# A change to a kernel

A Trainium2 kernel in raw Bass. Each change is traced through the code before it is run; then its result is given, and at the end why.

## The inputs

From the reference program:

~~~python
kernel_name = 'mk_adj_resnorm_d4_adj_r2_85d72c'
~~~

The reference program's inputs, by name, type and shape:

~~~text
x: float32 [8, 1024, 128]
adj: float32 [1024, 1024]
L0_gnn_g_w: float32 [257]
L0_gnn_g_b: float32 []
L0_gnn_weight: float32 [128, 128]
L0_gnn_bias: float32 [128]
L1_gnn_w: float32 [128, 128]
L1_gnn_a_src: float32 [128]
L1_gnn_a_dst: float32 [128]
L2_gnn_Theta1: float32 [640, 128]
L2_gnn_bias: float32 [128]
L3_gnn_weight_1: float32 [128, 128, 7]
~~~

## The kernel

This version passes the check below. Parts that the changes do not touch are left out, as marked.

~~~python
from contextlib import ExitStack
import concourse.bass as bass
from concourse import mybir
ALU = mybir.AluOpType
ACT = mybir.ActivationFunctionType
F32 = mybir.dt.float32
F32R = mybir.dt.float32r
BF16 = mybir.dt.bfloat16
U8 = mybir.dt.uint8
P = 128
S = 2
Q4 = 4
# ... lines 13 to 30 left out
):
    B, N, D = x.shape
    NB = N // P
# ... lines 34 to 51 left out
    with ctx:
# ... lines 53 to 68 left out
        r5, r5r = twice("r5", 2 * N)
        h_ext = sb("h_ext", [P, S, NB, D + 1])
        ident = sb("ident", [P, P])
        eps_t = sb("eps_t", [P, NB])
        half_t = sb("half_t", [P, NB])
        minus_t = sb("minus_t", [P, NB])
        w0 = sb("w0", [P, D + 2])
        w1 = sb("w1", [P, D + 2])
        a_sd = sb("a_sd", [P, 2])
        w_r = sb("w_r", [P, 1])
        gb = sb("gb", [P, 1])
        g_i = sb("g_i", [P, 1])
        bias0 = sb("bias0", [P, D])
        bias2 = sb("bias2", [P, D])
        w2 = sb("w2", [P, 3, D])
        w3 = sb("w3", [P, 4, D])
        s_j = sb("s_j", [P, NB, S, 1])
# ... lines 86 to 96 stand in the diff
        e_d8 = sb("e_d8", [P, B, NB])
        top = sb("top", [P, NB])
        z_t = sb("z_t", [P, NB])
        m_t = sb("m_t", [P, NB])
        shift = sb("shift", [P, B, 2, NB])
        r_den = sb("r_den", [P, NB])
        stats = sb("stats", [P, 2, Q4, 6])
        stats1 = sb("stats1", [P, NB, 6])
        mv0 = sb("mv0", [P, NB, S, 2])
        mv1 = sb("mv1", [P, S, NB, 2])
        mv2 = sb("mv2", [P, NB, S, 2])
        mv3 = sb("mv3", [P, 2, Q4, 2])
        var_e = sb("var_e", [P, NB])
        neg_m = sb("neg_m", [P, NB])
        rs0 = sb("rs0", [P, NB, S])
        nm0 = sb("nm0", [P, NB, S])
        rs1 = sb("rs1", [P, S, NB])
# ... lines 114 to 117 left out
        RING = 5
        ring = ctx.enter_context(nc.psum_tensor("ring", [P, RING, 512], F32))
        att = ctx.enter_context(nc.psum_tensor("att", [P, 3, 512], F32))
        GROUPS = [(0, 3), (3, 3), (6, 2)]
        TILES = 4
        def pair_of(p):
            return xq[p // 2][:, :, 2 * (p % 2):2 * (p % 2) + 2, :]
# ... lines 125 to 163 left out
        assert sum(SQ_MAXIMA) == 4 * NB
        place, kinds = {}, []
        def unit(kind, *name):
            place[name] = len(kinds)
            kinds.append(kind)
        def unit_x(p, s):
            for half in range(2):
                unit("a", "x", p, s, half)
        def unit_v(p):
            for s in range(S):
                for g in range(3):
                    unit("d", "v", p, s, g)
        def unit_at(ib):
            for half in range(2):
                unit("d", "at", ib, half)
        def unit_turn(p, s):
            for half in range(2):
                unit("a", "turn", p, s, half)
        def unit_head(p, s):
            for g in range(3):
                unit("a", "head", p, s, g)
        for s in range(S):
# ... lines 186 to 194 stand in the diff
        unit("d", "row", 0, 0)
        unit("d", "row", 0, 1)
        for ib in range(2, NB):
            if ib + 1 < NB:
                unit_at(ib + 1)
            unit("d", "row", 0, ib)
            if ib >= NB - 3 and ib < NB - 1:
# ... lines 202 to 208 stand in the diff
            for ib in range(2, NB):
                unit("d", "row", p, ib)
                if ib == 2:
                    if p == PAIRS - 1:
                        unit("a", "shift", 1)
                    unit_turn(p - 1, 0)
                if ib == 3:
                    unit_head(p - 1, 0)
                if ib == 4:
                    unit("a", "dst", S * p - S)
                    unit_turn(p - 1, 1)
                    if p + 1 < PAIRS:
                        unit_x(p + 1, 0)
                if ib == 5:
                    unit_head(p - 1, 1)
                    if p + 1 < PAIRS:
                        unit_x(p + 1, 1)
                    if p > 1:
                        unit("a", "shift", S * p - 2 * S)
                if ib == 6:
                    unit("a", "dst", S * p - S + 1)
        for u in range(2 * NB):
            unit("d", "sq", u)
            if u == 0:
                unit("a", "shift", 3)
# ... lines 234 to 237 left out
            if u == 2:
                unit("a", "dst", B - 2)
                unit_head(PAIRS - 1, 1)
            if u == 3:
                unit("a", "dst", B - 1)
            if u in SQ_SHIFT:
                unit("a", "shift", SQ_SHIFT[u])
        for p in range(PAIRS):
            for t in range(NB // 2):
                unit("a", "t", p, t)
            for ib in range(NB):
                unit("d", "y", p, ib)
            if p == 0:
                unit("a", "shift", B - 1)
            for hop in range(2):
                for ib in range(NB):
                    unit("d", "h", p, hop, ib)
        for p in range(PAIRS):
            for half in range(2):
                for s in range(S):
                    unit("a", "ut", p, half, s)
                    if half == 0 and s == 0:
                        for t in range(NB // 2):
                            unit("a", "t3", p, t)
            for ib in range(NB):
                unit("d", "z", p, ib)
        for q in range(QUADS):
            for ib in range(NB):
                unit("d", "f", q, ib)
        order = [kinds[:u + 1].count(kinds[u]) for u in range(len(kinds))]
# ... lines 268 to 276 left out
        made = sem("made")
# ... lines 278 to 285 left out
        unit_ready = sem("unit_ready")
        freed = {"a": sem("freed_by_scalar"), "d": sem("freed_by_vector")}
# ... lines 288 to 293 left out
        dst_out = [sem(f"dst_out{b}") for b in range(B)]
# ... lines 295 to 329 left out
        def v_view(bank, n):
            return ring[:, bank, 0:n * (D + 2)].rearrange("p (k c) -> p k c", c=D + 2)
        @block.sync
        def _(sp):
            def load_x(p):
                for s in range(S):
                    sp.dma_start(pair_of(p)[:, :, s, :], x_v[S * p + s]).then_inc(x_in[p], 16)
            def keep_h(b):
                sp.wait_ge(freed["a"], order[place["head", b // S, b % S, 2]])
                sp.dma_start(h_kept[b], h_stage).then_inc(h_saved[b], 16)
            def dst_to_row(b):
                sp.wait_ge(freed["a"], order[place["dst", b]])
                sp.dma_start(dst_row[b].rearrange("(ib p) -> ib p", p=P), dst_t[0:NB, b % S, :]).then_inc(dst_out[b], 16)
            def spread_dst(b):
                sp.wait_ge(dst_out[b], 16)
# ... lines 345 to 349 left out
            def shift_to_row(b):
                sp.wait_ge(freed["a"], order[place["shift", b]])
                sp.dma_start(shift_row[b].rearrange("(k ib p) -> (k ib) p", p=P, k=2),
                             shift_t[0:2 * NB, b % S, :]).then_inc(shift_out[b], 16)
# ... lines 354 to 369 left out
            sp.wait_ge(unit_ready, place["row", 0, NB - 1] + 1)
# ... lines 371 to 379 left out
            sp.wait_ge(unit_ready, place["row", 1, NB - 1] + 1)
# ... lines 381 to 410 left out
            for ib in range(NB):
                sp.wait_ge(unit_ready, place["h", PAIRS - 1, 1, ib] + 1)
# ... lines 413 to 416 left out
            for ib in range(NB):
                sp.wait_ge(unit_ready, place["ut", PAIRS - 1, ib // 4, S - 1] + 1)
# ... lines 419 to 429 left out
        def _(pe):
            begun = [0]
            def bank(*name):
                u = place[name]
                if u >= RING:
                    pe.wait_ge(freed[kinds[u - RING]], order[u - RING])
                return u % RING
            def ready(ins, *name):
                assert begun[0] == place[name], (name, begun[0])
                begun[0] += 1
                ins.then_inc(unit_ready, 1)
            def transposes_x(p, s):
                if s == 0:
                    pe.wait_ge(x_in[p], 32)
                for half in range(2):
                    b = bank("x", p, s, half)
                    for k in range(4):
                        last = nc.tensor.transpose(ring[:, b, k * P:(k + 1) * P],
                                                   pair_of(p)[:, half * 4 + k, s, :], ident[:])
                    ready(last, "x", p, s, half)
            def transposes_adj(ib):
                pe.wait_ge(adj_in[ib], 16)
                for half in range(2):
                    b = bank("at", ib, half)
                    for k in range(4):
                        jb = half * 4 + k
                        last = nc.tensor.transpose(ring[:, b, k * P:(k + 1) * P],
                                                   staged(ib)[:, jb * P:(jb + 1) * P], ident[:])
                    ready(last, "at", ib, half)
            def values(p):
                for s in range(S):
                    pe.wait_ge(freed["a"], order[place["x", p, s, 1]])
                    for g, (b0, n) in enumerate(GROUPS):
                        b = bank("v", p, s, g)
                        for k in range(n):
# ... lines 465 to 489 stand in the diff
                if p == 0:
# ... lines 491 to 496 stand in the diff
                                         start=(jb == 0 and n == 0), stop=False)
# ... lines 498 to 504 stand in the diff
                ready(last, "row", p, ib)
            def turn(p, s):
                for half in range(2):
                    pe.wait_ge(norm0_done, 2 * p + half + 1)
                    b = bank("turn", p, s, half)
                    for k in range(4):
                        last = nc.tensor.transpose(ring[:, b, k * P:(k + 1) * P],
                                                   pair_of(p)[:, half * 4 + k, s, :], ident[:])
                    ready(last, "turn", p, s, half)
            def heads(p, s):
                pe.wait_ge(freed["a"], order[place["turn", p, s, 1]])
                for g, (b0, n) in enumerate(GROUPS):
                    b = bank("head", p, s, g)
                    for k in range(n):
                        last = nc.tensor.matmul(v_view(b, n)[:, k, :], x_th[:, (b0 + k) * P:(b0 + k + 1) * P],
                                                w1[:], start=True, stop=True)
                    ready(last, "head", p, s, g)
            def turn_dst(b):
                pe.wait_ge(freed["a"], order[place["head", b // S, b % S, 2]])
                u = bank("dst", b)
                ready(nc.tensor.transpose(ring[0:NB, u, 0:P], e_sd[:, b, :, 1], ident[:]), "dst", b)
            def turn_shift(b):
                pe.wait_ge(shift_ready, b + 1)
                u = bank("shift", b)
                ready(nc.tensor.transpose(ring[0:2 * NB, u, 0:P], shift[:, b, :, :].rearrange("p k n -> p (k n)"), ident[:]),
# ... lines 530 to 543 left out
            def square(u):
# ... lines 545 to 547 left out
                b = bank("sq", u)
# ... lines 549 to 554 left out
                ready(last, "sq", u)
# ... lines 556 to 560 left out
            def cheb_transposes(p):
                pe.wait_ge(norm1_done, S * p + S)
                for t in range(NB // 2):
                    b = bank("t", p, t)
                    for k in range(2):
                        for s in range(S):
                            last = nc.tensor.transpose(ring[:, b, (k * S + s) * P:(k * S + s + 1) * P],
                                                       pair_of(p)[:, 2 * t + k, s, :], ident[:])
                    ready(last, "t", p, t)
            def cheb_first(p, ib):
                if p == 0 and ib == 0:
                    pe.wait_ge(w2_ready, 1)
                pe.wait_ge(freed["a"], order[place["t", p, ib // 2]])
                b = bank("y", p, ib)
                ready(times_w(b, ib, w2[:, 0, :], True), "y", p, ib)
            def cheb_row(p, hop, ib):
                if p == 0 and hop == 0:
                    pe.wait_ge(a_lo_done, ib + 1)
                b = bank("h", p, hop, ib)
                for jb in range(NB):
                    if ib == 0:
                        before = place["y", p, jb] if hop == 0 else place["h", p, 0, jb]
                        pe.wait_ge(freed["d"], order[before])
# ... lines 584 to 586 left out
                ready(times_w(b, ib, w2[:, hop + 1, :], False), "h", p, hop, ib)
            def conv_transposes(p):
                pe.wait_ge(norm2_done, 2 * p + 2)
                for t in range(NB // 2):
                    b = bank("t3", p, t)
                    for k in range(2):
                        for s in range(S):
                            last = nc.tensor.transpose(ring[:, b, (k * S + s) * P:(k * S + s + 1) * P],
                                                       pair_of(p)[:, 2 * t + k, s, :], ident[:])
                    ready(last, "t3", p, t)
            def conv_hop(p, half, s):
# ... lines 598 to 602 left out
                b = bank("ut", p, half, s)
# ... lines 604 to 608 left out
                ready(last, "ut", p, half, s)
            def conv_products(p, ib):
                if ib == 0:
                    pe.wait_ge(freed["a"], order[place["ut", p, 1, S - 1]])
                b = bank("z", p, ib)
# ... lines 614 to 619 left out
                ready(last, "z", p, ib)
            def conv_last(q, ib):
                if q == 0:
                    pe.wait_ge(at_in[ib], 64)
                b = bank("f", q, ib)
                for jb in range(NB):
                    if ib == 0:
                        pe.wait_ge(freed["d"], order[place["z", 2 * q + 1, jb]])
                    for n, (a, lo) in enumerate(((at_hi, 0), (at_hi, 1), (at_lo, 0))):
                        last = nc.tensor.matmul(ring[:, b, :], a[:, jb, ib * P:(ib + 1) * P],
                                                zq(q, lo)[:, jb, :, :].rearrange("p s d -> p (s d)"),
                                                start=(jb == 0 and n == 0), stop=(jb == NB - 1 and n == 2))
                ready(last, "f", q, ib)
            pe.wait_ge(made, 1)
            for s in range(S):
                transposes_x(0, s)
            pe.wait_ge(w_in, 16 * 7)
# ... lines 637 to 649 stand in the diff
            relation_mix(0, 1)
            for ib in range(2, NB):
                if ib + 1 < NB:
                    transposes_adj(ib + 1)
                relation_hop(0, ib)
                relation_mix(0, ib)
                if ib >= NB - 3 and ib < NB - 1:
# ... lines 657 to 666 stand in the diff
                    relation_hop(p, ib)
                    relation_mix(p, ib)
                    if ib == 2:
                        if p == PAIRS - 1:
                            turn_shift(1)
                        turn(p - 1, 0)
                    if ib == 3:
                        if p == 1:
                            pe.wait_ge(wsd_done, 1)
                        heads(p - 1, 0)
                    if ib == 4:
                        turn_dst(S * p - S)
                        turn(p - 1, 1)
                        if p + 1 < PAIRS:
                            transposes_x(p + 1, 0)
                    if ib == 5:
                        heads(p - 1, 1)
                        if p + 1 < PAIRS:
# ... lines 685 to 740 left out
        def _(act):
            def copy_x(p, s):
                if p == 1 and s == 0:
                    act.wait_ge(mask_made, NB // 2 + 2)
                for half in range(2):
                    u = place["x", p, s, half]
                    act.wait_ge(unit_ready, u + 1)
                    nc.scalar.activation(x_t0(p)[:, s, half * HALF:(half + 1) * HALF], ring[:, u % RING, :], ACT.Copy,
                                         accum_out=x_sum[:, s, half:half + 1]).then_inc(freed["a"], 1)
            def value_high(p):
                for s in range(S):
                    for g, (b0, n) in enumerate(GROUPS):
                        u = place["v", p, s, g]
                        act.wait_ge(unit_ready, u + 1)
                        nc.scalar.activation(v_hi[:, b0:b0 + n, s, :], v_view(u % RING, n)[:, :, 0:D], ACT.Copy,
                                             scale=w_r[:, 0:1]).then_inc(v_hi_done, 1)
            def copy_small(to, n, *name):
                u = place[name]
                act.wait_ge(unit_ready, u + 1)
# ... lines 760 to 768 stand in the diff
                    act.wait_ge(unit_ready, u + 1)
                    nc.scalar.activation(at_hi[:, 4 * half:4 * half + 4, ib * P:(ib + 1) * P],
                                         ring[:, u % RING, :].rearrange("p (k c) -> p k c", k=4),
                                         ACT.Copy).then_inc(hi_done, 1)
            def norm0(p, half):
                act.wait_ge(nm0_ready, 2 * p + half + 1)
                for ib in range(4 * half, 4 * half + 4):
                    for s in range(S):
                        blk = pair_of(p)[:, ib, s, :]
                        last = nc.scalar.activation(blk, blk, ACT.Identity, bias=nm0[:, ib, s:s + 1],
                                                    scale=rs0[:, ib, s:s + 1])
                last.then_inc(norm0_done, 1)
            def copy_turn(p, s):
                if p == 0 and s == 0:
                    act.wait_ge(mask_made, NB)
                for half in range(2):
                    u = place["turn", p, s, half]
                    act.wait_ge(unit_ready, u + 1)
                    nc.scalar.activation(x_th[:, half * HALF:(half + 1) * HALF], ring[:, u % RING, :],
                                         ACT.Copy).then_inc(freed["a"], 1)
            def copy_heads(p, s):
# ... lines 790 to 792 left out
                for g, (b0, n) in enumerate(GROUPS):
                    u = place["head", p, s, g]
                    act.wait_ge(unit_ready, u + 1)
                    src = v_view(u % RING, n)
                    to = h_ext[:, s, b0:b0 + n, 0:D] if p == 0 else h_stage[:, b0:b0 + n, :]
                    nc.scalar.activation(to, src[:, :, 0:D], ACT.Copy)
                    nc.scalar.activation(e_sd[:, b, b0:b0 + n, :], src[:, :, D:D + 2], ACT.Copy).then_inc(freed["a"], 1)
            def copy_dst(b):
                u = place["dst", b]
                if b >= S:
                    act.wait_ge(dst_out[b - S], 16)
                act.wait_ge(unit_ready, u + 1)
                nc.scalar.activation(dst_t[0:NB, b % S, :], ring[0:NB, u % RING, 0:P], ACT.Copy).then_inc(freed["a"], 1)
            def copy_shift(b):
# ... lines 807 to 809 left out
                act.wait_ge(unit_ready, u + 1)
                nc.scalar.activation(shift_t[0:2 * NB, b % S, :], ring[0:2 * NB, u % RING, 0:P],
                                     ACT.Copy).then_inc(freed["a"], 1)
# ... lines 813 to 816 left out
            def norm1(b):
                p, s = b // S, b % S
                act.wait_ge(nm1_ready, b + 1)
                for ib in range(NB):
                    blk = pair_of(p)[:, ib, s, :]
# ... lines 822 to 824 left out
            def block_high(jb):
                act.wait_ge(block_ready[jb % 2], 16 * (jb // 2 + 1))
                nc.scalar.activation(block_hi(jb), block_in(jb), ACT.Copy).then_inc(block_hi_done, 1)
            def square_high(u):
                if u >= 2:
                    act.wait_ge(sq_saved[u % 2], 32 * (u // 2))
                act.wait_ge(unit_ready, place["sq", u] + 1)
                nc.scalar.activation(square_out(u, 0), ring[:, place["sq", u] % RING, :],
                                     ACT.Copy).then_inc(sq_hi_done, 1)
            def plain_high(n):
# ... lines 835 to 837 left out
                nc.scalar.activation(at_hi[:, :, n * P:(n + 1) * P], at_lo_plain[:, :, n * P:(n + 1) * P],
                                     ACT.Copy).then_inc(a_hi_done, 1)
            def copy_t(kind, p, t):
                u = place[kind, p, t]
                act.wait_ge(unit_ready, u + 1)
                nc.scalar.activation(x_t[:, 2 * t:2 * t + 2, :, :].rearrange("p k s d -> p (k s d)"),
                                     ring[:, u % RING, :], ACT.Copy).then_inc(freed["a"], 1)
            def high(p, k, ib):
# ... lines 846 to 851 left out
                act.wait_ge(unit_ready, u + 1)
                nc.scalar.activation(z(k, 0)[:, ib, :], ring[:, u % RING, 0:S * D], ACT.Copy).then_inc(z_hi_done, 1)
            def norm2(p, half):
                act.wait_ge(nm2_ready, 2 * p + half + 1)
                for ib in range(4 * half, 4 * half + 4):
                    for s in range(S):
                        blk = pair_of(p)[:, ib, s, :]
# ... lines 859 to 861 left out
            def x_high(p):
                if p == 0:
                    act.wait_ge(masked, NB * B)
                else:
                    act.wait_ge(unit_ready, place["ut", p - 1, 1, S - 1] + 1)
                nc.scalar.activation(x_split(0), pair_of(p), ACT.Copy).then_inc(x_hi_done, 1)
            def copy_u(p, half, s):
                u = place["ut", p, half, s]
                act.wait_ge(unit_ready, u + 1)
                nc.scalar.activation(u_t[:, s, half * HALF:(half + 1) * HALF], ring[:, u % RING, :],
                                     ACT.Copy).then_inc(freed["a"], 1)
            def conv_high(p, ib):
                u = place["z", p, ib]
                act.wait_ge(unit_ready, u + 1)
                nc.scalar.activation(zq(p // 2, 0)[:, ib, 2 * (p % 2):2 * (p % 2) + 2, :],
                                     ring[:, u % RING, :].rearrange("p (s c) -> p s c", s=S)[:, :, 0:D],
                                     ACT.Copy).then_inc(zq_hi_done, 1)
            col = g_w.rearrange("(n a) -> n a", a=1)
            act.dma_start(w0[:, 0:D], w_rel).then_inc(w_in, 16)
            act.dma_start(w0[:, D:D + 1], col[D:2 * D, :]).then_inc(w_in, 16)
            act.dma_start(w0[:, D + 1:D + 2], col[0:D, :]).then_inc(w_in, 16)
            act.dma_start(w_r[:], g_w[2 * D:2 * D + 1].partition_broadcast(P)).then_inc(w_in, 16)
            act.dma_start(gb[:], g_b.rearrange("(a b) -> a b", a=1)[0].partition_broadcast(P)).then_inc(w_in, 16)
            act.dma_start(bias0[:], b_rel.partition_broadcast(P)).then_inc(w_in, 16)
            act.dma_start(g_i[:], col[D:2 * D, :]).then_inc(w_in, 16)
            act.dma_start(w1[:, 0:D], w_att).then_inc(att_in, 16)
            act.dma_start(a_sd[:, 0:1], a_src.rearrange("(n a) -> n a", a=1)).then_inc(att_in, 16)
            act.dma_start(a_sd[:, 1:2], a_dst.rearrange("(n a) -> n a", a=1)).then_inc(att_in, 16)
            for s in range(S):
                copy_x(0, s)
            act.wait_ge(w_in, 16 * 7)
            value_high(0)
            u = place["wt",]
            act.wait_ge(unit_ready, u + 1)
            nc.scalar.activation(att_w_t, ring[:, u % RING, 0:P], ACT.Copy).then_inc(freed["a"], 1)
            act.wait_ge(freed["a"], order[u])
            act.sem_inc(wt_done, 1)
            copy_weighted(0)
            copy_small(w1[:, D:D + 2], 2, "wsd")
            act.wait_ge(freed["a"], order[place["wsd",]])
# ... lines 902 to 913 stand in the diff
                copy_turn(p - 1, 0)
                copy_heads(p - 1, 0)
                copy_dst(S * p - S)
                copy_turn(p - 1, 1)
                if p + 1 < PAIRS:
                    copy_x(p + 1, 0)
                copy_heads(p - 1, 1)
                if p + 1 < PAIRS:
                    copy_x(p + 1, 1)
                if p > 1:
                    copy_shift(S * p - 2 * S)
                copy_dst(S * p - S + 1)
                if p == PAIRS - 1:
                    block_high(0)
                    expo(0)
                    expo(1)
# ... lines 930 to 1004 left out
        def _(dve):
            count = [0]
            def link(ins):
                count[0] += 1
                ins.then_inc(step, 1)
                dve.wait_ge(step, count[0])
            def value_low(p):
                for s in range(S):
                    for g, (b0, n) in enumerate(GROUPS):
                        u = place["v", p, s, g]
                        src = v_view(u % RING, n)
                        dve.wait_ge(v_hi_done, p * 2 * 3 + s * 3 + g + 1)
                        nc.vector.scalar_tensor_tensor(
                            out=v_lo[:, b0:b0 + n, s, :], in0=src[:, :, 0:D], scalar=w_r[:, 0:1],
                            in1=v_hi[:, b0:b0 + n, s, :].bitcast(F32), op0=ALU.mult, op1=ALU.subtract)
                        nc.vector.tensor_copy(s_j[:, b0:b0 + n, s, :], src[:, :, D + 1:D + 2]).then_inc(freed["d"], 1)
            def mask_plain(n):
                dve.wait_ge(adj_in[n], 16)
                nc.vector.tensor_scalar(mask_n[:, n, :], staged(n), 0.0, FAR, ALU.is_le, ALU.mult).then_inc(mask_made, 1)
            def at_low(ib):
                for half in range(2):
                    dve.wait_ge(hi_done, 2 * ib + half + 1)
                    sl = (slice(None), slice(4 * half, 4 * half + 4), slice(ib * P, (ib + 1) * P))
                    nc.vector.tensor_tensor(at_lo[sl], ring[:, place["at", ib, half] % RING, :].rearrange("p (k c) -> p k c", k=4),
                                            at_hi[sl].bitcast(F32), ALU.subtract).then_inc(freed["d"], 1)
# ... lines 1030 to 1046 stand in the diff
                dve.wait_ge(unit_ready, u + 1)
                nc.vector.tensor_tensor(pair_of(p)[:, ib, :, :], ring[:, u % RING, 0:S * D].rearrange("p (s d) -> p s d", s=S),
                                        row[:], ALU.add).then_inc(freed["d"], 1)
                dve.wait_ge(freed["d"], order[u])
                for s in range(S):
                    last = nc.vector.bn_stats(stats[:, ib % 2, s, :], pair_of(p)[:, ib, s, :])
                link(last)
                if p > 0 and ib % 4 == 0:
                    dve.wait_ge(nm0_ready, 2 * (p - 1) + ib // 4 + 1)
                for s in range(S):
                    last = nc.vector.bn_aggr(mv0[:, ib, s, :], stats[:, ib % 2, s, :])
                last.then_inc(mv0_ready, 1)
            def maximum(b, b0, b1):
                if b0 == 0:
                    dve.wait_ge(dst_in[b % S], 16 * (b // S + 1))
                    nc.vector.tensor_scalar(e_d2[:, b, :], e_sd[:, b, :, 1], SLOPE, None, ALU.mult)
                    nc.vector.tensor_scalar(e_d8[:, b, :], e_sd[:, b, :, 1], 1.0 - SLOPE, None, ALU.mult)
                for ib in range(b0, b1):
                    count[0] += 1
                    nc.vector.tensor_tensor_reduce(unwanted[:], mask_n[:, ib, :], dst_bc(b % S), 1.0, 3 * FAR,
                                                   ALU.add, ALU.max, top[:, ib:ib + 1]).then_inc(step, 1)
# ... lines 1068 to 1070 left out
                src = e_sd[:, b, :, 0]
                link(nc.vector.tensor_tensor(z_t[:], src, top[:], ALU.add))
                link(nc.vector.scalar_tensor_tensor(out=m_t[:], in0=z_t[:], scalar=SLOPE, in1=z_t[:],
                                                    op0=ALU.mult, op1=ALU.max))
                nc.vector.tensor_tensor(shift[:, b, 0, :], src, m_t[:], ALU.subtract)
                nc.vector.scalar_tensor_tensor(out=shift[:, b, 1, :], in0=src, scalar=SLOPE, in1=m_t[:],
                                               op0=ALU.mult, op1=ALU.subtract).then_inc(shift_ready, 1)
            def scores(g):
# ... lines 1079 to 1083 left out
                nc.vector.scalar_tensor_tensor(out=pt(g), in0=shift_bc(b % S, 0), scalar=e_d8[:, b, jb:jb + 1],
                                               in1=shift_bc(b % S, 1), op0=ALU.add, op1=ALU.max).then_inc(leaky_done, 1)
                dve.wait_ge(leaky_done, g + 1)
                nc.vector.scalar_tensor_tensor(out=pt(g), in0=mask_t[:, jb, :], scalar=FAR, in1=pt(g),
                                               op0=ALU.mult, op1=ALU.add).then_inc(masked, 1)
            def attended(b):
                p, s = b // S, b % S
                dve.wait_ge(tile_free, NB * (b + 1))
                for k0, (b0, n) in enumerate(GROUPS):
                    src = att[:, k0, 0:n * (D + 1)].rearrange("p (k c) -> p k c", c=D + 1)
                    last = nc.vector.reciprocal(r_den[:, b0:b0 + n], src[:, :, D])
                link(last)
                for k0, (b0, n) in enumerate(GROUPS):
                    for k in range(n):
                        blk = pair_of(p)[:, b0 + k, s, :]
                        last = nc.vector.scalar_tensor_tensor(
                            out=blk, in0=att[:, k0, k * (D + 1):k * (D + 1) + D],
                            scalar=r_den[:, b0 + k:b0 + k + 1], in1=blk, op0=ALU.mult, op1=ALU.add)
                last.then_inc(att_free, 1)
            def attended_stats(b):
                p, s = b // S, b % S
                dve.wait_ge(att_free, b + 1)
                for ib in range(NB):
                    last = nc.vector.bn_stats(stats1[:, ib, :], pair_of(p)[:, ib, s, :])
                link(last)
# ... lines 1109 to 1117 left out
            def square_low(u):
                dve.wait_ge(sq_hi_done, u + 1)
                nc.vector.tensor_tensor(square_out(u, 1), ring[:, place["sq", u] % RING, :],
# ... lines 1121 to 1126 left out
            def low(p, k, ib):
# ... lines 1128 to 1132 left out
                nc.vector.tensor_tensor(z(k, 1)[:, ib, :], ring[:, u % RING, 0:S * D], z(k, 0)[:, ib, :].bitcast(F32),
                                        ALU.subtract).then_inc(freed["d"], 1)
            def chebyshev(p, ib):
                u = place["h", p, 1, ib]
                blk = pair_of(p)[:, ib, :, :].rearrange("p s d -> p (s d)")
                dve.wait_ge(unit_ready, u + 1)
                nc.vector.tensor_tensor(y_t[:], ring[:, u % RING, 0:S * D].rearrange("p (s d) -> p s d", s=S),
                                        bias2[:].unsqueeze(1).broadcast_to([P, S, D]), ALU.add).then_inc(freed["d"], 1)
                dve.wait_ge(freed["d"], order[u])
                link(nc.vector.scalar_tensor_tensor(out=blk, in0=y_t[:].rearrange("p s d -> p (s d)"), scalar=0.0,
                                                    in1=blk, op0=ALU.max, op1=ALU.add))
                for s in range(S):
                    last = nc.vector.bn_stats(stats[:, ib % 2, s, :], pair_of(p)[:, ib, s, :])
                link(last)
# ... lines 1147 to 1151 left out
            def x_low(p):
                dve.wait_ge(x_hi_done, p + 1)
                nc.vector.tensor_tensor(x_split(1), pair_of(p), x_split(0).bitcast(F32), ALU.subtract).then_inc(x_lo_done, 1)
            def conv_low(p, ib):
                u = place["z", p, ib]
                sl = (slice(None), ib, slice(2 * (p % 2), 2 * (p % 2) + 2), slice(None))
                src = ring[:, u % RING, :].rearrange("p (s c) -> p s c", s=S)
                dve.wait_ge(zq_hi_done, p * NB + ib + 1)
                nc.vector.tensor_tensor(zq(p // 2, 1)[sl], src[:, :, 0:D], zq(p // 2, 0)[sl].bitcast(F32), ALU.subtract)
                nc.vector.tensor_tensor(pair_of(p)[:, ib, :, :], src[:, :, D:2 * D], pair_of(p)[:, ib, :, :],
                                        ALU.add).then_inc(freed["d"], 1)
            def convolved(q, ib):
                u = place["f", q, ib]
                blk = xq[q][:, ib, :, :]
                dve.wait_ge(unit_ready, u + 1)
                nc.vector.tensor_tensor(blk, ring[:, u % RING, :].rearrange("p (s d) -> p s d", s=Q4), blk,
                                        ALU.add).then_inc(freed["d"], 1)
                dve.wait_ge(freed["d"], order[u])
                for s in range(Q4):
                    last = nc.vector.bn_stats(stats[:, ib % 2, s, :], xq[q][:, ib, s, :])
                link(last)
# ... lines 1173 to 1175 left out
            def norm3(q, ib):
                dve.wait_ge(rs3_ready, q * NB + ib + 1)
                for s in range(Q4):
                    blk = xq[q][:, ib, s, :]
                    last = nc.vector.tensor_scalar(blk, blk, mv3[:, ib % 2, s, 0:1], rs3[:, ib % 2, s:s + 1],
                                                   ALU.subtract, ALU.mult)
                last.then_inc(normed, 1)
            def cheb_weights():
                dve.wait_ge(theta_in, 16)
                th = theta_all
                nc.vector.tensor_tensor(w2[:, 1, :], th[:, 1, :], th[:, 3, :], ALU.add)
                link(nc.vector.tensor_tensor(w2[:, 0, :], th[:, 2, :], th[:, 4, :], ALU.add))
                link(nc.vector.tensor_tensor(w2[:, 2, :], th[:, 0, :], w2[:, 0, :], ALU.subtract))
                nc.vector.tensor_scalar(w2[:, 0, :], w2[:, 0, :], 2.0, None, ALU.mult).then_inc(w2_ready, 1)
            def conv_weights():
                dve.wait_ge(conv_in, 16)
                cv = conv_all.rearrange("p (o k) -> p k o", k=K_CONV)
                nc.vector.tensor_copy(w3[:, 1, :], cv[:, 0, :])
                for k, to in ((1, 3), (2, 0), (3, 2)):
                    last = nc.vector.tensor_tensor(w3[:, to, :], cv[:, k, :], cv[:, k + 3, :], ALU.add)
# ... lines 1196 to 1206 stand in the diff
            relation(0, 0)
            relation(0, 1)
            for ib in range(2, NB):
                if ib + 1 < NB:
                    mask_plain(ib + 1)
                    at_low(ib + 1)
# ... lines 1213 to 1218 stand in the diff
                else:
                    maximum(S * (p - 2), 0, 3)
                sums(p)
                relation(p, 0)
                relation(p, 1)
                if p == 1:
                    mask_turned(4)
                    mask_turned(5)
                else:
                    maximum(S * (p - 2), 3, 5)
                relation(p, 2)
                if p == 1:
                    mask_turned(6)
                    mask_turned(7)
                else:
                    maximum(S * (p - 2), 5, 7)
                relation(p, 3)
# ... lines 1236 to 1321 left out
        def _(pool):
            count = [0]
            tt = pool.tensor_tensor
            def link(ins):
                count[0] += 1
                ins.then_inc(pool_step, 1)
                pool.wait_ge(pool_step, count[0])
            def roots(mv, rs, nm, grid, done):
                tt(neg_m[:].rearrange("p (a b) -> p a b", b=grid), mv[:, :, :, 0],
                   minus_t[:].rearrange("p (a b) -> p a b", b=grid), ALU.mult)
                link(tt(var_e[:].rearrange("p (a b) -> p a b", b=grid), mv[:, :, :, 1],
                        eps_t[:].rearrange("p (a b) -> p a b", b=grid), ALU.add))
                link(tt(rs, var_e[:].rearrange("p (a b) -> p a b", b=grid),
                        half_t[:].rearrange("p (a b) -> p a b", b=grid), ALU.pow))
                link(tt(nm, neg_m[:].rearrange("p (a b) -> p a b", b=grid), rs, ALU.mult))
# ... lines 1337 to 1355 left out
            def save_at(jb):
                if jb == 0:
                    pool.wait_ge(freed["d"], order[place["at", NB - 1, 1]])
# ... lines 1359 to 1362 left out
            def save_square(u):
                jb, half = u // 2, u % 2
                pool.wait_ge(freed["d"], order[place["sq", u]])
# ... lines 1366 to 1368 left out
            pool.memset(ident[:], 0.0).then_inc(zeroed, 1)
            pool.wait_ge(zeroed, 1)
            pool.affine_select(out=ident[:], in_=ident[:], compare_op=ALU.not_equal, fill=1.0,
                               base=0, pattern=[[-1, P]], channel_multiplier=1).then_inc(made, 1)
# ... lines 1373 to 1375 left out
            link(pool.memset(minus_t[:], -1.0))
            for p in range(PAIRS):
# ... lines 1378 to 1382 left out
                if p == PAIRS - 2:
                    pool.wait_ge(unit_ready, place["row", p, NB - 1] + 1)
                    load_block(0)
            pool.wait_ge(unit_ready, place["row", PAIRS - 1, NB - 1] + 1)
            load_block(1)
            for u in range(2 * NB):
                if u % 2 == 1 and u // 2 + 2 < NB:
                    pool.wait_ge(unit_ready, place["sq", u] + 1)
# ... lines 1391 to 1396 left out
            pool.wait_ge(unit_ready, place["sq", 2 * NB - 1] + 1)
# ... lines 1398 to 1406 left out
            for n in range(QUADS * NB):
# ... lines 1408 to 1411 left out
                link(tt(var_e[:, 0:Q4], mv3[:, k, :, 1], eps_t[:, 0:Q4], ALU.add))
# ... lines 1413 to 1434 left out
~~~

## The check

Each version is built for the chip and then run in the instruction-level simulator with its race detector on. The run must end, and the outputs must be finite and agree with the reference within bounds. A version can fail by a data race, a semaphore race, a deadlock, NaN or inf, wrong values, a read of memory that it has not written, or a refusal by the build. The simulator fills memory that was never written with NaN and refuses most reads of bytes that still belong to an earlier tile.

## Change 1, to the kernel above

~~~diff
--- before.py
+++ after.py
@@ -86,11 +86,11 @@
         x_sum = sb("x_sum", [P, S, 2])
         u_sb = sb("u_sb", [P, S])
         mix = sb("mix", [P, S, D])
-        att_w_t = mix[:, 0, :]
         row = sb("row", [P, S, D])
         y_t = row
         dst_t = sb("dst_t", [P, S, P])
         shift_t = sb("shift_t", [P, S, P])
+        att_w_t = shift_t[:, 0, :]
         unwanted = sb("unwanted", [P, N], BF16)
         e_sd = sb("e_sd", [P, B, NB, 2])
         e_d2 = sb("e_d2", [P, B, NB])
@@ -186,9 +186,11 @@
             unit_x(0, s)
         unit_v(0)
         unit("a", "wt")
+        unit("d", "mix", 0)
         unit("a", "u", 0)
         unit("a", "wsd")
         unit_at(0)
+        unit("a", "turned", 0)
         unit_at(1)
         unit("d", "sum", 0)
         unit_at(2)
@@ -202,7 +204,9 @@
                 unit_x(1, ib - (NB - 3))
         for p in range(1, PAIRS):
             unit_v(p)
+            unit("d", "mix", p)
             unit("a", "u", p)
+            unit("a", "turned", p)
             unit("d", "sum", p)
             unit("d", "row", p, 0)
             unit("d", "row", p, 1)
@@ -465,25 +469,34 @@
                             last = nc.tensor.matmul(v_view(b, n)[:, k, :], x_t0(p)[:, s, (b0 + k) * P:(b0 + k + 1) * P],
                                                     w0[:], start=True, stop=True)
                         ready(last, "v", p, s, g)
+            def input_sums(p):
+                b = bank("mix", p)
+                pe.wait_ge(freed["a"], order[place["x", p, S - 1, 1]])
+                for s in range(S):
+                    for half in range(2):
+                        last = nc.tensor.matmul(ring[:, b, s * D:(s + 1) * D],
+                                                x_sum[:, s, half:half + 1].to_broadcast([P, P]), w0[:, 0:D],
+                                                start=(half == 0), stop=(half == 1))
+                ready(last, "mix", p)
             def weighted_inputs(p):
                 b = bank("u", p)
-                pe.wait_ge(freed["d"], order[place["v", p, S - 1, 2]])
-                for s in range(S):
-                    for jb in range(NB):
-                        last = nc.tensor.matmul(ring[:, b, s * P:(s + 1) * P], pair_of(p)[:, jb, s, :],
-                                                s_j[:, jb, s, :].to_broadcast([P, P]),
-                                                start=(jb == 0), stop=(jb == NB - 1))
+                for jb in range(NB):
+                    if jb % 3 == 0:
+                        pe.wait_ge(freed["d"], order[place["v", p, S - 1, jb // 3]])
+                    last = nc.tensor.matmul(ring[0:S, b, 0:S * D], s_j[:, jb, :, 0], pair_of(p)[:, jb, :, :],
+                                            start=(jb == 0), stop=(jb == NB - 1))
                 ready(last, "u", p)
-            def sums(p):
-                b = bank("sum", p)
+            def turn_weighted(p):
+                b = bank("turned", p)
                 pe.wait_ge(freed["a"], order[place["u", p]])
                 for s in range(S):
-                    for half in range(2):
-                        nc.tensor.matmul(ring[:, b, s * D:(s + 1) * D],
-                                         x_sum[:, s, half:half + 1].to_broadcast([P, P]), w0[:, 0:D],
-                                         start=(half == 0), stop=(half == 1))
+                    last = nc.tensor.transpose(ring[:, b, s * S:(s + 1) * S], dst_t[0:S, s, :], ident[0:S, 0:S])
+                ready(last, "turned", p)
+            def weighted_sums(p):
+                b = bank("sum", p)
+                pe.wait_ge(freed["a"], order[place["turned", p]])
                 for s in range(S):
-                    last = nc.tensor.matmul(ring[:, b, (S + s) * D:(S + s + 1) * D],
+                    last = nc.tensor.matmul(ring[:, b, s * D:(s + 1) * D],
                                             u_sb[:, s:s + 1].to_broadcast([P, P]), w0[:, 0:D], start=True, stop=True)
                 ready(last, "sum", p)
             def relation_hop(p, ib):
@@ -491,6 +504,8 @@
                     pe.wait_ge(freed["d"], order[place["at", ib, 1]])
                 b = bank("row", p, ib)
                 for jb in range(NB):
+                    if ib == 0 and jb % 3 == 0:
+                        pe.wait_ge(freed["d"], order[place["v", p, S - 1, jb // 3]])
                     for n, (a, v) in enumerate(((at_hi, v_hi), (at_hi, v_lo), (at_lo, v_hi))):
                         nc.tensor.matmul(ring[:, b, 0:S * D], a[:, jb, ib * P:(ib + 1) * P],
                                          v[:, jb, :, :].rearrange("p s d -> p (s d)"),
@@ -498,7 +513,7 @@
             def relation_mix(p, ib):
                 b = place["row", p, ib] % RING
                 if ib == 0:
-                    pe.wait_ge(freed["d"], order[place["sum", p]])
+                    pe.wait_ge(freed["d"], order[place["mix", p]])
                 for s in range(S):
                     last = nc.tensor.matmul(ring[:, b, s * D:(s + 1) * D], x_t0(p)[:, s, ib * P:(ib + 1) * P],
                                             mix[:, s, :], start=False, stop=(s == S - 1))
@@ -637,13 +652,15 @@
             values(0)
             pe.wait_ge(att_in, 48)
             ready(nc.tensor.transpose(ring[:, bank("wt"), 0:P], w1[:, 0:D], ident[:]), "wt")
+            input_sums(0)
             weighted_inputs(0)
             pe.wait_ge(wt_done, 1)
             ready(nc.tensor.matmul(ring[:, bank("wsd"), 0:2], att_w_t, a_sd[:], start=True, stop=True), "wsd")
             transposes_adj(0)
+            turn_weighted(0)
             transposes_adj(1)
             relation_hop(0, 0)
-            sums(0)
+            weighted_sums(0)
             transposes_adj(2)
             relation_hop(0, 1)
             relation_mix(0, 0)
@@ -657,10 +674,12 @@
                     transposes_x(1, ib - (NB - 3))
             for p in range(1, PAIRS):
                 values(p)
+                input_sums(p)
                 weighted_inputs(p)
                 relation_hop(p, 0)
-                sums(p)
+                turn_weighted(p)
                 relation_hop(p, 1)
+                weighted_sums(p)
                 relation_mix(p, 0)
                 relation_mix(p, 1)
                 for ib in range(2, NB):
@@ -760,9 +779,16 @@
                 nc.scalar.activation(to, ring[:, u % RING, 0:n], ACT.Copy).then_inc(freed["a"], 1)
             def copy_weighted(p):
                 u = place["u", p]
+                if p >= S:
+                    for b in range(S * p - 2 * S, S * p - S):
+                        act.wait_ge(dst_out[b], 16)
                 act.wait_ge(unit_ready, u + 1)
-                nc.scalar.activation(u_sb[:], ring[:, u % RING, 0:S * P].rearrange("p (s c) -> p s c", s=S)[:, :, 0],
+                nc.scalar.activation(dst_t[0:S, :, :].rearrange("p s c -> p (s c)"), ring[0:S, u % RING, 0:S * D],
                                      ACT.Copy).then_inc(freed["a"], 1)
+            def copy_turned(p):
+                u = place["turned", p]
+                act.wait_ge(unit_ready, u + 1)
+                nc.scalar.activation(u_sb[:], ring[:, u % RING, 0:S * S:S + 1], ACT.Copy).then_inc(freed["a"], 1)
             def at_high(ib):
                 for half in range(2):
                     u = place["at", ib, half]
@@ -902,12 +928,15 @@
             act.sem_inc(wsd_done, 1)
             for ib in range(NB):
                 at_high(ib)
+                if ib == 0:
+                    copy_turned(0)
                 if ib >= NB - 2:
                     copy_x(1, ib - (NB - 2))
             norm0(0, 0)
             for p in range(1, PAIRS):
                 value_high(p)
                 copy_weighted(p)
+                copy_turned(p)
                 norm0(p - 1, 1)
                 if p == PAIRS - 1:
                     copy_shift(1)
@@ -1030,17 +1059,22 @@
             def mask_turned(jb):
                 nc.vector.tensor_scalar(mask_t[:, jb, :], at_hi[:, jb, :].bitcast(F32), 0.0, None,
                                         ALU.is_le).then_inc(mask_t_made, 1)
+            def mixes(p):
+                u = place["mix", p]
+                dve.wait_ge(unit_ready, u + 1)
+                src = ring[:, u % RING, 0:S * D].rearrange("p (s d) -> p s d", s=S)
+                for t in range(S):
+                    nc.vector.scalar_tensor_tensor(out=mix[:, t, :], in0=src[:, t, :], scalar=g_i[:, 0:1],
+                                                   in1=ident[:], op0=ALU.mult, op1=ALU.add)
+                nc.vector.scalar_tensor_tensor(out=row[:], in0=src, scalar=gb[:, 0:1],
+                                               in1=bias0[:].unsqueeze(1).broadcast_to([P, S, D]),
+                                               op0=ALU.mult, op1=ALU.add).then_inc(freed["d"], 1)
             def sums(p):
                 u = place["sum", p]
+                dve.wait_ge(freed["d"], order[place["mix", p]])
                 dve.wait_ge(unit_ready, u + 1)
-                src = ring[:, u % RING, :].rearrange("p (k s d) -> p k s d", k=2, s=S)
-                for t in range(S):
-                    nc.vector.scalar_tensor_tensor(out=mix[:, t, :], in0=src[:, 0, t, :], scalar=g_i[:, 0:1],
-                                                   in1=ident[:], op0=ALU.mult, op1=ALU.add)
-                link(nc.vector.tensor_tensor(row[:], src[:, 1, :, :],
-                                             bias0[:].unsqueeze(1).broadcast_to([P, S, D]), ALU.add))
-                nc.vector.scalar_tensor_tensor(out=row[:], in0=src[:, 0, :, :], scalar=gb[:, 0:1],
-                                               in1=row[:], op0=ALU.mult, op1=ALU.add).then_inc(freed["d"], 1)
+                nc.vector.tensor_tensor(row[:], ring[:, u % RING, 0:S * D].rearrange("p (s d) -> p s d", s=S), row[:],
+                                        ALU.add).then_inc(freed["d"], 1)
                 dve.wait_ge(freed["d"], order[u])
             def relation(p, ib):
                 u = place["row", p, ib]
@@ -1196,11 +1230,12 @@
                 last.then_inc(w3_ready, 1)
             dve.wait_ge(w_in, 16 * 7)
             value_low(0)
+            dve.wait_ge(made, 1)
+            mixes(0)
             mask_plain(0)
             at_low(0)
             mask_plain(1)
             at_low(1)
-            dve.wait_ge(made, 1)
             sums(0)
             mask_plain(2)
             at_low(2)
@@ -1213,6 +1248,7 @@
                 relation(0, ib)
             for p in range(1, PAIRS):
                 value_low(p)
+                mixes(p)
                 if p == 1:
                     for jb in range(4):
                         mask_turned(jb)
~~~

### Trace

1. The hunks in order:
 - `att_w_t` moves from `mix[:, 0, :]` to `shift_t[:, 0, :]`.
 - Units `mix` (d) and `turned` (a) join the list for every p.
 - PE gets `input_sums`. `weighted_inputs` becomes [2, 256] in PSUM. `turn_weighted` and `weighted_sums` are new.
 - `relation_hop` waits on v groups, and `relation_mix` waits on `mix`.
 - The PE call order changes.
 - ACT `copy_weighted` writes `dst_t[0:2]`, and `copy_turned` writes `u_sb`.
 - DVE `sums` is split into `mixes` and `sums`, and the `made` wait moves up.

2. Unit numbers for p=0: x 0..3, v 4..9, wt 10, mix 11, u 12, wsd 13, at0 14 and 15, turned 16, at1 17 and 18, sum 19, at2 20 and 21, row0 22, row1 23. PE calls `ready` as wt, mix, u, wsd, at0, turned, at1, sum, at2, row0. This satisfies `assert begun[0] == place[name]`. `relation_hop(0, 0)` opens early but calls no `ready`.

3. Can the early hop reuse a live bank? Row0 is 22 % 5 = 2. Its previous owner is unit 17, and `bank` waits for that. Sum takes bank 4, at2 takes 0 and 1, and row1 takes 3. None of them is bank 2, so the open accumulation keeps its bits.

4. For p>=1, call mix m: v is m-6..m-1, u m+1, turned m+2, sum m+3, row0 m+4, row1 m+5. PE runs mix, u, hop0, turned, hop1, sum, mix0, mix1. Hop0 waits for m-1, turned for m-3, hop1 for m, which is the `mixes` release, and sum for m-2. Hop1 reuses bank m % 5 only after DVE has read it. Row0's bank differs from those of turned, sum and row1. `ready` order is m+2, m+3, m+4, m+5, as placed.

5. Do the `freed` counts match engine order? ACT at p=0: x, wt, u, wsd, then `at_high(0)`, which increments `hi_done`, then turned, then x of pair 1. DVE: v, mix, at0, at1, sum, at2. For p>=1 ACT does u, turned, then the optional shift 1, matching its unit at `ib == 2`. DVE does v, mix, sum, rows. Both match `order`.

6. Deadlock at p=0: hop0 needs unit 17 freed by `at_low(1)`, which needs `at_high(1)`, which follows `copy_turned(0)`. Unit 16 is issued before at1 and needs only u freed, which `copy_weighted(0)` has done. DVE reaches `mixes(0)` after `value_low(0)`, and `made` comes from Pool's beginning. No cycle appears. At p>=1 `norm0(p - 1, 1)` stands after `copy_turned(p)`. PE reaches turned after hop0, which needs v groups and unit m-1, all from `value_low(p)`. That depends on ACT's earlier `value_high(p)`. This closes too.

7. Partial v waits: jb 0, 3 and 6 wait for group 0, 1 and 2 at s=1. GROUPS covers blocks 0-2, 3-5 and 6-7, so each wait covers its blocks, and s=0 comes earlier in the count. DVE itself waits `v_hi_done`, so `v_hi` is covered as well. `s_j` is written by the incrementing `tensor_copy`. Blocks 1, 2, 4, 5 and 7 inherit their group's wait.

8. `weighted_inputs` computes out[k, s*D+d] = sum of s_j[., k] * x[., s, d]. The lhsT is [128, 2] and rhs is [128, 2, 128], 256 columns into 1 KiB of one bank. The output starts at partition 0. Start is set at jb 0 and stop at jb 7. The out AP is 2-D while rhs is 3-D; element counts agree, but whether the builder insists on equal rank is not printed. `pair_of(p)` still holds x, because `relation(p, 0)` overwrites it only after the later row unit.

9. `turn_weighted` transposes `dst_t[0:2, s, :]` to [128, 2] at columns 2s and 2s+1, with a 2x2 identity. `0:S * S:S + 1` is 0:4:3, which gives columns 0 and 3, that is (k=0, s=0) and (k=1, s=1). Those are the wanted diagonals, with d on partitions, the layout the broadcast lhsT needs. Every byte read was written. The second transpose clears only bits; the Trainium skill's PSUM page says `first_mm` clears bits and leaves data.

10. `dst_t` sharing: does a DMA still read it when `copy_weighted(p)` writes? Iteration p-1 produces dst 2p-4 and 2p-3. The loop `range(S * p - 2 * S, S * p - S)` waits for exactly those. At p=2 these are 0 and 1, and at p=3 they are 2 and 3. At p=1 no dst has existed yet. Conversely, `copy_dst` waits for its own dst unit, which PE issues after turned. PE's read waits `freed["a"]` for u.

11. Could the new `dst_out` wait hang? ACT has already copied dst 2p-3 at the end of iteration p-1. SP's exact sequence is left out. The printed row-end waits concern only rows 0 and 1, and neither needs `copy_weighted(2)`. No cycle is shown.

12. `att_w_t`: written by ACT, then `wt_done`, then read by wsd. `copy_shift(0)` writes that slot only after `unit_ready` for a shift unit, later in PE order. `mixes(0)` no longer shares its bytes, so it may run before wsd.

13. `x_sum` and `u_sb`: `input_sums` waits for x(p, 1, 1), whose instruction also carries the accumulator. The next `copy_x` waits for x units that PE issues later. `u_sb` is rewritten only after the next turned unit, later than `weighted_sums(p)`. Both reads precede the rewrites.

14. DVE: `mixes` writes `mix` after the mix unit, which PE issues after `relation_mix(p - 1, 7)`. `row` was last read by `relation(p - 1, 7)`, and DVE waited for its completion. `sums` reads `row` after waiting for `freed["d"]` at mix, which replaces the removed `link`. The skill's Vector page warns that same-engine read-after-write needs such a semaphore, and one is there. The value is src*gb + bias + weighted, as before. Each instruction has one PSUM tensor input. `relation_mix` waits for `mix` only, and row data is DVE-ordered.

15. Weighing: numbering, banks, counts, layout and overlays all close. The riskiest new access is the overlay of `dst_t` against the outgoing DMAs, closed by `act.wait_ge(dst_out[b], 16)`. What remains is the builder's view of the 2-D/3-D matmul operands and the unseen SP order. The forecast is that the version passes.

Verdict before the run: it passes the check (chance of passing: 80 in 100).

### Result

The version passed the check. It also gave the right result on a Trainium2 chip.

## Why change 1 passed

A near version failed with a data race:

~~~text
RaceCondition: Single-core race (core 0)
WRITE(mix) without proper synchronization with prior op WRITE(mix) which is Activation instruction #21, but this WRITE is only synchronized with Activation instructions through #20.
Prior Instruction I-5884 : ACT Activation wait:S[unit_ready]>=11 out=[dt.float32@mix_set:[[256, 128], [1, 128]]] in=[dt.float32@ring_set:[[2560, 128], [1, 128]], 0, 1, 0] func=ActivationFunctionType.Copy  update:S[freed_by_scalar]++1
[cut]
~~~

From that version to this one:

~~~diff
--- before.py
+++ after.py
@@ -87,9 +87,9 @@
         u_sb = sb("u_sb", [P, S])
         mix = sb("mix", [P, S, D])
-        att_w_t = mix[:, 0, :]
         row = sb("row", [P, S, D])
         y_t = row
         dst_t = sb("dst_t", [P, S, P])
         shift_t = sb("shift_t", [P, S, P])
+        att_w_t = shift_t[:, 0, :]
         unwanted = sb("unwanted", [P, N], BF16)
         e_sd = sb("e_sd", [P, B, NB, 2])
@@ -208,6 +208,6 @@
             unit("a", "u", p)
             unit("a", "turned", p)
+            unit("d", "sum", p)
             unit("d", "row", p, 0)
-            unit("d", "sum", p)
             unit("d", "row", p, 1)
             for ib in range(2, NB):
@@ -679,7 +679,7 @@
                 relation_hop(p, 0)
                 turn_weighted(p)
-                relation_mix(p, 0)
                 relation_hop(p, 1)
                 weighted_sums(p)
+                relation_mix(p, 0)
                 relation_mix(p, 1)
                 for ib in range(2, NB):
~~~

The place most easily broken is the start of `mix`. `mixes(0)` waits only for unit 11, `unit_ready` at 12. `input_sums(0)` behind it waits for the last x copy, not for the `wt` copy. So nothing orders DVE's write of `mix[:, 0, :]` after ACT's copy of unit 10, nor after PE's `wsd` read of `att_w_t`.

The near version kept `att_w_t = mix[:, 0, :]`. Its message names the ACT copy with `wait:S[unit_ready]>=11` writing `mix`, and a later write ordered only through ACT #20. The later writer is likely the first instruction of `mixes(0)`, since DVE's last ACT wait is `v_hi_done`.

`att_w_t = shift_t[:, 0, :]` removes the shared bytes. The new owner is safe: `copy_shift` writes on ACT, after `act.wait_ge(freed["a"], order[u])` has confirmed the `wt` copy, and after `unit_ready` for a shift unit that PE issues later than `wsd`.

The kernel before the change kept the overlay safely. Its `sums(0)` waited for a sum unit that PE issued after `wsd`, itself behind `wt_done`. The hunks that reorder sum and row 0 touch neither access. The rule, that two writers of the same bytes on different engines need an ordering wait, comes from the message.

The trace in hindsight. The forecast was right. Step 12 decided it: `mixes(0)` "no longer shares its bytes", so it may run before `wsd`, and the shift copies come later. Step 15 ranked the `dst_t` overlay as the riskiest access, whereas the near run's message points at the `att_w_t` overlay. Step 6 slips once: unit 16 needs more than `u` freed, because `bank("turned", 0)` also waits for unit 11, the last owner of its bank, which `mixes(0)` frees. That wait closes too, since `mixes(0)` depends on nothing later, so the verdict is untouched. Recounted: unit 10 is `wt`, 11 `mix`, 22 row 0 in bank 2; the diagonal columns are 0 and 3; at p=2 the `dst_out` waits are 0 and 1. Step 8's doubt about the 2-D output beside a 3-D operand is settled by the pass. Step 11 rested on left-out SP lines; the completed runs show no hang there.

To carry over. When a write is moved earlier onto a buffer that another name overlays, check that its new waits still cover the other name's last writer and reader, and that any new home for the overlay is ordered too.
